# A change to a kernel

A Trainium2 kernel in raw Bass. Each change is traced through the code before it is run; then its result is given, and at the end why.

## The inputs

From the reference program:

~~~python
kernel_name = 'mk_decoder_preln_d2_seqx_r8_fa7af5'
~~~

The reference program's inputs, by name, type and shape:

~~~text
x: float32 [32, 64, 512]
ctx_4096: float32 [32, 64, 512]
mask_1x1xSxS2_ff0: float32 [1, 1, 64, 64]
mask_SxS2_bk0: bool [64, 64]
L0_attn_q_weight: float32 [512, 512]
L0_attn_q_scale: float32 [512]
L0_attn_k_weight: float32 [128, 512]
L0_attn_k_scale: float32 [128]
L0_attn_v_weight: float32 [128, 512]
L0_attn_v_scale: float32 [128]
L0_attn_o_weight: float32 [512, 512]
L0_attn_o_scale: float32 [512]
L0_xattn_Wq: float32 [4096, 512]
L0_xattn_Wk: float32 [1024, 512]
L0_xattn_Wv: float32 [1024, 512]
L0_xattn_Wo: float32 [512, 4096]
L0_xattn_q_norm_w: float32 [128]
L0_xattn_k_norm_w: float32 [128]
L0_ffn_c1_w: float32 [16, 512]
L0_ffn_c2_w: float32 [1792, 16]
L0_ffn_w1: float32 [1792, 512]
L0_ffn_w2t: float32 [1792, 512]
L1_attn_Wqkv: float32 [512, 544]
L1_attn_Wo: float32 [512, 512]
L1_xattn_w_q: float32 [512, 512]
L1_xattn_w_k: float32 [128, 512]
L1_xattn_w_v: float32 [128, 512]
L1_xattn_w_out: float32 [512, 512]
L1_ffn_weight: float32 [512, 512]
L1_ffn_lora_A: float32 [8, 512, 16]
L1_ffn_lora_B: float32 [8, 16, 512]
L1_ffn_gw1: float32 [32, 512]
L1_ffn_gb1: float32 [32]
L1_ffn_ln_gamma: float32 [32]
L1_ffn_ln_beta: float32 [32]
L1_ffn_gw2: float32 [8, 32]
L1_ffn_gb2: float32 [8]
~~~

## The kernel

This version passes the check below. Parts that the changes do not touch are left out, as marked.

~~~python
from contextlib import ExitStack
import numpy as np
import concourse.bass as bass
from concourse import mybir
F32 = mybir.dt.float32
F32R = mybir.dt.float32r
U8 = mybir.dt.uint8
ALU = mybir.AluOpType
ACT = mybir.ActivationFunctionType
AX_X = mybir.AxisListType.X
P = 128
D = 512
KC = D // P
TOK = 2048
TILES = TOK // P
ST = 4
STOK = ST * P
NST = TILES // ST
SEQ = 64
SB = STOK // SEQ
HD = 16
CH = P // HD
# ... lines 23 to 26 left out
        self.sem, self.base, self.per = sem, base, per
    def at(self, i, k):
        return i * self.per + (self.base + k)
    def before(self, i):
        return i * self.per + self.base
class Signals:
# ... lines 33 to 35 left out
    def get(self, name, per, passes, had=0):
        sig = Sig(self.sems[name], self.total[name] - had, per)
        self.total[name] += per * passes - had
        return sig
# ... lines 40 to 48 left out
    def sig(self, name, per=1, passes=NST, had=0):
        return self.signals.get(name, per, passes, had)
# ... lines 51 to 62 left out
        last = eng.matmul(out, a, b, start=(n == 0), stop=(n == len(steps) - 1))
    return last
def x_tile(X, i, t):
    at = i % NST if isinstance(i, int) else i
    return X[:, bass.ds((at * ST + t) * D, D)]
class LayerNorm:
    FIRST = {name: n + 1 for n, name in enumerate(
        ("stat0", "aggr0", "stat1", "aggr1", "inv0", "stat2", "aggr2", "inv1", "stat3", "aggr3", "inv2", "inv3"))}
    def __init__(self, mem, X, ident, eps, wrap=0, width=STOK, xn=None, by_tile=False, groups=NST, kept=None, had=False,
                 small=None):
# ... lines 73 to 93 left out
        self.turned = mem.sig("xn_turned", ST, groups, ST if had else 0)
# ... lines 95 to 136 left out
    def normed(self, eng, i, t):
        if t == 0:
            eng.wait_ge(self.stat.sem, self.stat.at(i, 2 * ST + 1))
            eng.wait_ge(self.turned.sem, self.turned.before(i))
# ... lines 141 to 146 left out
    def tensor_turn(self, eng, i, t, bank):
# ... lines 148 to 151 left out
        last.then_inc(self.turned.sem, 1)
# ... lines 153 to 156 left out
    def scalar_hi(self, eng, i, t, bank):
        eng.wait_ge(self.turned.sem, self.turned.at(i, t + 1))
        eng.activation(self._part(self.buffers(i)[0] if self.in_other else self.hi, t), bank[:, :].rearrange("p (k n) -> p k n", k=KC),
                       ACT.Copy).then_inc(self.hi_ready.sem, 1)
# ... lines 161 to 174 left out
def small_attention(nc, signals, kinds, X, consts, drams, prefix, early=None, out=None, lead=None):
    ident, eps, ones, headmask = consts["ident"], consts["eps"], consts["ones"], consts["headmask"]
    sign, pair = kinds == ("sign",), kinds == ("alibi", "cross")
    assert sign or pair
    NG = NST * len(kinds)
    kind = [kinds[i // NST] for i in range(NG)]
    NX = NG + (NST if pair else 0)
    NP = 2 * ST
    RING = 8
    LAG = 3
    PTS = 4
    LASTP = NP * NG
    plan = attention_plan(NG, pair)
    SLOTS = len(plan)
    with ExitStack() as ctx:
        mem = Memory(ctx, nc, prefix, signals)
# ... lines 191 to 205 left out
        qT = mem.sb("qT", [P, 2, KC, STOK])
        Kbd = mem.sb("Kbd", [P, 2, SB, 4, SEQ])
        vT = mem.sb("vT", [P, STOK])
        Vbd = mem.sb("Vbd", [P, 2, SB, 4, 2 * HD])
        T = mem.sb("T", [P, RING, CH, SEQ])
        mx = mem.sb("row_max", [P, 4, CH])
        rs = mem.sb("row_sum", [P, 2, 2 * CH])
        ri = mem.sb("row_inv", [P, 2, 2, CH])
        PT = mem.sb("PT", [P, PTS, 2, 2, P])
# ... lines 215 to 218 left out
        if sign:
# ... lines 220 to 232 left out
            EARLY = {2 * NP + n: n for n in range(3 * KC)}
        S = [mem.ps2(f"S{n}") for n in range(2)]
        G = [mem.ps(f"G{n}") for n in range(2)]
        TP = mem.ps("TP")
        O = mem.ps("O")
        n_small = 16 * (2 if sign else 4)
        small = mem.sig("small_landed", n_small, 1)
        w_landed = [mem.sig(f"weight_landed_{n}", 16, 1 if sign else 3, 16 if pair and n < 3 else 0) for n in range(4)]
        w_hi = mem.sig("weights_hi", 4 if sign else 27, 1, len(LEAD) if pair else 0)
        w_lo = mem.sig("weights_lo", 0 if sign else 25, 1, len(LEAD) if pair else 0)
# ... lines 243 to 253 left out
        PRE = 5 if sign else 2
        pre = mem.sig("prologue_vector", PRE, 1)
        pre_pool = mem.sig("prologue_pool", 7 if sign else 1, 1)
        def sig(name, per):
            return mem.sig(name, per, NG)
        k_done, kbd_ready = sig("k_product", 1), sig("kbd_ready", 1)
        q_done, q_ready = sig("q_product", KC), sig("q_ready", KC)
        vt_done, vt_ready = sig("vT_product", 1), sig("vT_ready", 1)
        v_done, v_ready = sig("v_turned", 1), sig("v_ready", 1)
        s_done = sig("scores", NP)
        s_read = sig("scores_read", 0 if sign else 2 * NP)
        summed = sig("vector_chain", NP)
        inv_ready = sig("inverse_sums", NP)
        norm_ready = sig("probabilities", 2 * NP)
        max_ready = sig("row_max_ready", 2 * NP)
        sub_ready = sig("shifted", 2 * NP)
        exp_ready = sig("exponentials", 2 * NP)
        t_done, pt_ready = sig("probs_turned", 2 * NP), sig("PT_ready", 2 * NP)
        pv_done = sig("values_product", NP)
        oh_ready, ol_ready = sig("oT_hi_ready", ST), sig("oT_lo_ready", ST)
        y_done = sig("y_product", ST)
        y_added = sig("y_added", ST * (2 if sign else 1))
        if pair:
            ctx_landed = mem.sig("ctx_landed", 32)
            cth_ready, ctl_ready = mem.sig("ctx_hi_ready", KC), mem.sig("ctx_lo_ready", KC)
        PK = lambda w: w[:, :, :]
        raws = [(rk, Wk), (rq, Wq), (rv, Wv), (ro, Wo)]
        if sign:
            pieces = {(0, name): (PK(raw), [PK(w[0])], n) for n, (name, (raw, w)) in enumerate(zip("kqvo", raws))}
            piece_order = [(0, name) for name in "kqvo"]
        else:
# ... lines 285 to 288 left out
            piece_order = [(0, name) for name in ("k", "q0", "q1", "q2", "q3", "v", "o0", "o1", "o2", "o3")]
            piece_order += [(1, name) for name in ("k", "q0", "v", "q1", "q2", "q3", "o0", "o1", "o2", "o3")]
            piece_order += [(2, name) for name in ("k", "q0", "v", "q1", "q2", "q3", "o")]
# ... lines 292 to 297 left out
        def weight_slots(s):
            found = [(1, name) for at, name in ((NP * 2 + 3, "k"), (NP * 2 + 4, "q0"), (NP * 2 + 5, "v"), (NP * 2 + 7, "q1"),
                                                (NP * 3 + 1, "q2"), (NP * 3 + 2, "q3"), (NP * 4 + 5, "o0"), (NP * 4 + 5, "o1"),
                                                (NP * 4 + 5, "o2"), (NP * 4 + 5, "o3")) if at == s]
            found += [(2, name) for at, name in ((NP * 6 + 3, "k"), (NP * 6 + 4, "q0"), (NP * 6 + 5, "v"), (NP * 6 + 6, "q1"),
# ... lines 303 to 343 left out
        def taken_early(s, part):
            if s >= SLOTS - 1 or s >= LASTP:
                return []
            rows = [item for item in filled(s, 1) if item[1][0] == "x"]
# ... lines 348 to 350 left out
            free = all(item in ys for item in filled(s, 0))
# ... lines 352 to 377 left out
        def _(eng):
# ... lines 379 to 399 left out
            else:
                for half in range(2):
                    eng.dma_start(table[half * SEQ:(half + 1) * SEQ, :, :, :, :], drams[0]["alibi"])\
                       .then_inc(small.sem, 16)
                    eng.dma_start(mraw[half * SEQ:(half + 1) * SEQ, :], drams[1]["mask"]).then_inc(small.sem, 16)
# ... lines 405 to 409 left out
                for i in range(NST, NG):
                    for half in range(2):
                        if i > NST or half > 0:
                            eng.wait_ge(cth_ready.sem, cth_ready.at(i - NST, 2 * half))
                            eng.wait_ge(ctl_ready.sem, ctl_ready.at(i - NST, 2 * half))
# ... lines 415 to 426 left out
        def _(eng):
            def keep(item):
# ... lines 429 to 440 left out
                elif name == "k":
                    eng.wait_ge(k_done.sem, k_done.at(i, 1))
                    for h in range(4):
                        m = headmask[:, h:h + 1]
                        last = eng.activation(Kbd[:, i % 2, :, h, :], bank[:, :].rearrange("p (b s) -> p b s", b=SB),
                                              ACT.Copy, scale=m)
                    last.then_inc(kbd_ready.sem, 1)
                elif name[0] == "q":
# ... lines 449 to 452 left out
                    eng.activation(qT[:, i % 2, c, :], bank[:, :], ACT.Copy,
                                   scale=qs[:, c:c + 1] if sign else HD ** -0.5).then_inc(q_ready.sem, 1)
                elif name == "vt":
                    eng.wait_ge(vt_done.sem, vt_done.at(i, 1))
                    eng.activation(vT[:, :], bank[:, :], ACT.Copy).then_inc(vt_ready.sem, 1)
                elif name == "vp":
# ... lines 459 to 461 left out
                    for e in range(2):
                        rows = slice(e * SEQ, (e + 1) * SEQ)
                        last = eng.activation(Vbd[rows, i % 2, :, :, e * HD:(e + 1) * HD],
                                              bank[rows, :].rearrange("p (b j d) -> p b j d", b=SB, j=4), ACT.Copy)
                    last.then_inc(v_ready.sem, 1)
            def exponent(u):
                eng.wait_ge(sub_ready.sem, sub_ready.at(0, u + 1))
                eng.activation(T[:, u % RING, :, :], T[:, u % RING, :, :], ACT.Exp).then_inc(exp_ready.sem, 1)
            def keep_PT(u):
# ... lines 471 to 477 stand in the diff
                eng.wait_ge(pv_done.sem, pv_done.at(0, 2 * n + 2))
                if n >= 2:
                    eng.wait_ge(y_done.sem, y_done.at(0, n - 1))
                eng.activation(oh[:, t % 2, :, :], O[:, :].rearrange("p (c n) -> p c n", c=KC), ACT.Copy,
                               scale=scp[:, KC + 1:KC + 2] if sign else 1.0).then_inc(oh_ready.sem, 1)
            def weight_hi(g, name):
                raw, w, n = pieces[g, name]
                eng.wait_ge(w_landed[n].sem, w_landed[n].at(g, 16))
                used = NST * g - 1
                if g > 0 and name == "k":
# ... lines 488 to 494 left out
                eng.activation(w[0], raw, ACT.Sign if sign else ACT.Copy).then_inc(w_hi.sem, 1)
# ... lines 496 to 499 left out
            def stage_context(i, k):
# ... lines 501 to 503 left out
                eng.activation(cth[:, k, :], craw[:, k % 2, :], ACT.Copy).then_inc(cth_ready.sem, 1)
# ... lines 505 to 530 left out
            for s in range(SLOTS):
# ... lines 532 to 551 left out
                if sign and s in EARLY:
                    n = EARLY[s]
                    eng.wait_ge(e_landed.sem, e_landed.at(0, 32 if n < 2 * KC else 48))
                    eng.activation(early_of[n][0], early_of[n][2], ACT.Copy).then_inc(e_hi.sem, 1)
# ... lines 556 to 565 left out
        def _(eng):
# ... lines 567 to 576 left out
            def shift(u):
                eng.wait_ge(max_ready.sem, max_ready.at(0, u + 1))
# ... lines 579 to 581 left out
            eng.memset(Vbd[:, :, :, :, :], 0.0).then_inc(pre_pool.sem, 1)
# ... lines 583 to 588 left out
            def add_chunks(n, dst, count):
                raw, _ = raws[n]
                eng.wait_ge(w_abs.sem, w_abs.at(0, n + 1))
                eng.tensor_tensor(dst, raw[:, 0, :], raw[:, 1, :], ALU.add).then_inc(pre_pool.sem, 1)
                eng.tensor_tensor(raw[:, 2, :], raw[:, 2, :], raw[:, 3, :], ALU.add).then_inc(pre_pool.sem, 1)
                eng.wait_ge(pre_pool.sem, pre_pool.at(0, count + 2))
                eng.tensor_tensor(dst, dst, raw[:, 2, :], ALU.add).then_inc(pre_pool.sem, 1)
            if sign:
# ... lines 597 to 599 left out
                def add_y(i, t):
                    eng.wait_ge(y_added.sem, y_added.at(i, 2 * t + 1))
                    xt = x_tile(X, i, t)
                    eng.tensor_tensor(xt, xt, ysc, ALU.add).then_inc(y_added.sem, 1)
# ... lines 604 to 618 left out
            else:
                for s in range(SLOTS):
                    if s < LASTP:
# ... lines 622 to 626 left out
                    if 0 < s < LASTP + 1:
# ... lines 628 to 634 left out
                    for i in range(NST, NG):
                        for k in stage_slots(i).get(s, ()):
                            stage_context(i, k)
                experts.pool_rest(eng)
        @block.vector
        def _(eng):
            count = [0]
            def step(ins):
                count[0] += 1
                ins.then_inc(pre.sem, 1)
# ... lines 645 to 658 stand in the diff
                    eng.wait_ge(sub_ready.sem, sub_ready.at(0, u - 3))
                eng.reduce_max(mx[:, u % 4, :], T[:, u % RING, :, :], AX_X).then_inc(max_ready.sem, 1)
# ... lines 661 to 674 stand in the diff
                eng.wait_ge(exp_ready.sem, exp_ready.at(0, 2 * s + 2))
                eng.reduce_sum(rs[:, s % 2, :], T[:, at:at + 2, :, :].rearrange("p u h s -> p (u h) s"), AX_X)\
                   .then_inc(summed.sem, 1)
                eng.wait_ge(summed.sem, summed.at(0, s + 1))
                if s >= 2:
                    eng.wait_ge(norm_ready.sem, norm_ready.at(0, 2 * s - 2))
                eng.reciprocal(ri[:, s % 2, :, :].rearrange("p u h -> p (u h)"), rs[:, s % 2, :])\
                   .then_inc(inv_ready.sem, 1)
            def low_o(n):
                t = n % ST
                eng.wait_ge(oh_ready.sem, oh_ready.at(0, n + 1))
                src = O[:, :].rearrange("p (c n) -> p c n", c=KC)
                if sign:
                    eng.scalar_tensor_tensor(ol[:, t % 2, :, :], src, scp[:, KC + 1:KC + 2],
                                             oh[:, t % 2, :, :].bitcast(F32), ALU.mult, ALU.subtract)\
                       .then_inc(ol_ready.sem, 1)
                else:
                    eng.tensor_tensor(ol[:, t % 2, :, :], src, oh[:, t % 2, :, :].bitcast(F32), ALU.subtract)\
                       .then_inc(ol_ready.sem, 1)
            def take(item):
# ... lines 695 to 708 left out
                elif name[0] == "y":
# ... lines 710 to 715 left out
                    else:
                        eng.tensor_tensor(xt, xt, bank[:, :], ALU.add).then_inc(y_added.sem, 1)
            def weight_sum(n, dst):
                raw, _ = raws[n]
                eng.wait_ge(w_abs.sem, w_abs.at(0, n + 1))
                eng.reduce_sum(dst[:, :], PK(raw).rearrange("p k n -> p n k"), AX_X).then_inc(w_sum.sem, 1)
# ... lines 722 to 802 left out
        def _(eng):
# ... lines 804 to 812 left out
            def make(item):
# ... lines 814 to 817 left out
                if item in had_by:
                    sig, count = freed(had_by[item])
                    eng.wait_ge(sig.sem, count)
                elif bank_no[item] >= len(G):
                    eng.wait_ge(s_read.sem, s_read.at(0, 2 * LASTP))
# ... lines 823 to 853 left out
                elif name == "vt":
# ... lines 855 to 859 left out
                elif name == "vp":
                    eng.wait_ge(vt_ready.sem, vt_ready.at(i, 1))
                    cols = ident[:, :].rearrange("p (j e d) -> p e j d", e=2, d=HD)
                    for b in range(SB):
                        for e in range(2):
                            last = eng.matmul(bank[e * SEQ:(e + 1) * SEQ, b * SEQ:(b + 1) * SEQ],
                                              vT[:, b * SEQ:(b + 1) * SEQ], cols[:, e, :, :], start=True, stop=True,
                                              tile_position=(0, e * SEQ))
                    last.then_inc(v_done.sem, 1)
                else:
                    t = int(name[1])
                    eng.wait_ge(oh_ready.sem, oh_ready.at(i, t + 1))
                    eng.wait_ge(ol_ready.sem, ol_ready.at(i, t + 1))
                    if i % NST == 0 and t == 0:
                        weights_ready(i, "o" if sign else "o3")
                    products(eng, bank[:, :], [((oh[:, t % 2, k, :], ol[:, t % 2, k, :]),
                                                part(Wo, lambda w: w[:, k, :])) for k in range(KC)])\
                        .then_inc(y_done.sem, 1)
            def scores(s):
                i, p = divmod(s, NP)
                t, half = divmod(p, 2)
                if p < 2:
                    eng.wait_ge(q_ready.sem, q_ready.at(i, 2 * half + 2))
                    eng.wait_ge(kbd_ready.sem, kbd_ready.at(i, 1))
                if s >= 2:
                    free = sub_ready if sign else s_read
# ... lines 886 to 899 stand in the diff
                if u >= 1:
                    eng.wait_ge(pt_ready.sem, pt_ready.at(0, u))
                for j in range(4):
                    last = eng.transpose(TP[:, j * P:(j + 1) * P], T[:, u % RING, 2 * j:2 * j + 2, :], ident[:, :])
                last.then_inc(t_done.sem, 1)
            def values(s):
                i, p = divmod(s, NP)
                t, half = divmod(p, 2)
                eng.wait_ge(pt_ready.sem, pt_ready.at(0, 2 * s + 2))
                if p == 0:
                    eng.wait_ge(v_ready.sem, v_ready.at(i, 1))
                if half == 0 and s >= 2:
                    eng.wait_ge(ol_ready.sem, ol_ready.at(0, s // 2))
                for b in range(2):
                    for r in range(2):
                        for g in range(2):
                            pair = 2 * r + g
# ... lines 917 to 923 stand in the diff
                eng.wait_ge(w_sum.sem, w_sum.at(0, 2))
                eng.wait_ge(pre_pool.sem, pre_pool.at(0, 4))
                for c in range(KC):
                    eng.matmul(O[:, c:c + 1], sum_q[:, c * P:(c + 1) * P], ones[:, 0:1], start=True, stop=True)
                eng.matmul(O[:, KC:KC + 1], sum_k[:, :], ones[:, 0:1], start=True, stop=True)
                eng.matmul(O[:, KC + 1:KC + 2], sum_v[:, :], ones[:, 0:1], start=True, stop=True)\
                    .then_inc(pre_pe.sem, 1)
            if sign:
                eng.wait_ge(constants.sem, constants.at(0, 32))
            for item in order[:len(first)]:
                make(item)
                if sign and item[1] == "q0":
                    sum_scales()
            for s in range(SLOTS):
                if LAG <= s < LASTP + LAG:
                    turn(2 * (s - LAG))
                if s < LASTP:
                    scores(s)
                if LAG + 1 <= s < LASTP + LAG + 1:
                    values(s - LAG - 1)
                for item in filled(s, 0):
                    make(item)
                if LAG <= s < LASTP + LAG:
                    turn(2 * (s - LAG) + 1)
                for item in filled(s, 1):
                    make(item)
            def free(n):
                sig, count = freed(last_in[n])
                eng.wait_ge(sig.sem, count)
            if pair:
                experts.tensor_rest(eng, TP, O, banks, free, lambda: weights_ready(NG, "o"))
LEAD = ("k", "q0", "q1", "q2", "q3", "v")
def attention_plan(groups, experts):
    n = 2 * ST
    plan = []
    for i in range(groups + 1):
# ... lines 960 to 962 left out
        if i == 0:
            a[0], b[0] = [(0, "q2")], [(0, "q3")]
            a[1], b[1] = [(0, "vt")], [(j, "x0"), (j, "x1")]
            a[2], b[2] = [(0, "vp")], [(j, "x2"), (j, "x3")]
            a[3], b[3] = [(j, "k")], [(j, "q0")]
        elif j < groups:
            b[0], b[1] = [(j, "x0"), (j, "x1")], [(j, "x2"), (j, "x3")]
            b[2], b[3] = [(j, "k")], [(j, "q0")]
        if j < groups:
            b[4], b[5], a[6], b[6], b[7] = [(j, "vt")], [(j, "q1")], [(j, "vp")], [(j, "q2")], [(j, "q3")]
            if not late:
                a[7] = [(i, "y0")]
        if later and i < groups:
            a[0] = [(i - 1, "y0")]
        if i > 0:
            for t in range(1, ST):
                if j < groups or experts:
                    a[2 * t - 1].append((i - 1, f"y{t}"))
                else:
                    b[2 * t - 2].append((i - 1, f"y{t}"))
        if j == groups and not experts:
            b[6].append((i, "y0"))
        if j == groups and experts:
            a[7] = [(i, "y0")]
# ... lines 987 to 991 left out
        at, y = n * groups, groups - 1
# ... lines 993 to 1014 left out
def sparse_ffn(nc, signals, X, consts, a, lead, nexts):
    NU = ST * NQ
    NORM = 6
    ROOMS = 3
    with ExitStack() as ctx:
        mem = Memory(ctx, nc, "ffn", signals)
# ... lines 1021 to 1032 left out
        I = [mem.ps(f"I{n}") for n in range(2)]
        H = [mem.ps(f"H{n}") for n in range(2)]
        TP = [mem.ps(f"TP{n}") for n in range(2)]
# ... lines 1036 to 1101 left out
        def _(eng):
            def high(n):
                r = n % ROOMS
                eng.wait_ge(landed[r].sem, landed[r].at(0, 16 * use(n)))
                eng.activation(pieces[n][2][0], raw(n), ACT.Copy).then_inc(w_hi.sem, 1)
            def keep_r(i):
                eng.wait_ge(r_done.sem, r_done.at(i, 1))
                eng.activation(rT[:, :], H[0][:, :], ACT.Copy).then_inc(r_ready.sem, 1)
            def next_high(name):
# ... lines 1111 to 1113 left out
                eng.activation(w[0], src, ACT.Copy).then_inc(next_hi.sem, 1)
# ... lines 1115 to 1120 left out
            def scalar_pass(i, more, fresh):
                for s in range(2, NU + 2):
# ... lines 1123 to 1135 left out
                    eng.activation(hh[:, u % 2, 0:n], TP[u % 2][:, 0:n], ACT.Copy).then_inc(hh_ready.sem, 1)
# ... lines 1137 to 1174 left out
        def _(eng):
# ... lines 1176 to 1179 left out
            def add_last_y(i, at):
                eng.wait_ge(o_done.sem, o_done.before(i))
                xt = x_tile(X, at, ST - 1)
                eng.tensor_tensor(xt, xt, Y[(ST - 1) % 2][:, :], ALU.add).then_inc(y_added.sem, 1)
            def vector_pass(i, more, fresh, before):
# ... lines 1185 to 1191 left out
                for s in range(NU + 3):
# ... lines 1193 to 1239 left out
                    if s - 8 == NQ * t and 0 <= t < ST - 1:
                        eng.wait_ge(o_done.sem, o_done.at(i, NQ * (t + 1)))
                        xt = x_tile(X, i, t)
                        eng.tensor_tensor(xt, xt, Y[t % 2][:, :], ALU.add).then_inc(y_added.sem, 1)
# ... lines 1244 to 1253 left out
        def second(eng, i, u, inside=None):
# ... lines 1255 to 1344 left out
class Experts:
# ... lines 1346 to 1351 left out
        self.tmp, self.rows, self.spread, self.tw = room["tmp"], room["rows"], room["spread"], room["weighted"]
        self.th, self.tl = room["hi"], room["lo"]
        at = {"landing": 0, "work": 0}
# ... lines 1355 to 1387 left out
        self.count = 0
# ... lines 1389 to 1416 left out
    def store(self, eng):
        rows = self.out.rearrange("(t p) d -> p t d", p=P)
# ... lines 1419 to 1426 left out
    def x_part(self, m, k, at=slice(0, STOK)):
# ... lines 1428 to 1467 left out
    def scalar_keep(self, eng, m, name, bank):
        if name == "ta":
            eng.wait_ge(self.a_done.sem, self.a_done.at(m, 1))
            eng.activation(self.tmp[:, m, :], bank[:, :], ACT.Copy, scale=1.0 / RANK).then_inc(self.a_kept.sem, 1)
        elif name == "ga":
# ... lines 1473 to 1475 left out
            eng.activation(self.rows[0:GW, m % 2, :], bank[0:GW, :], ACT.Copy).then_inc(self.r_kept.sem, 1)
        elif name == "gt":
            self.keep_hT(eng, 0, bank)
    def keep_hT(self, eng, b, bank):
# ... lines 1480 to 1483 left out
        eng.activation(self.hT[:, 0:n], bank[:, 0:n], ACT.Copy).then_inc(self.ht_kept.sem, 1)
# ... lines 1485 to 1494 left out
    def step(self, eng, ins):
        self.count += 1
        ins.then_inc(self.gch.sem, 1)
        eng.wait_ge(self.gch.sem, self.gch.at(0, self.count))
    def vector_take(self, eng, m, name, bank):
# ... lines 1500 to 1509 left out
        elif name[0] == "m":
# ... lines 1511 to 1513 left out
            eng.tensor_tensor(xt, xt, bank[:, :], ALU.add).then_inc(self.m_added.sem, 1)
# ... lines 1515 to 1680 left out
NG = 8
NH = 4
# ... lines 1683 to 1685 left out
def cross_attention(nc, signals, X, consts, a, early, room, lead):
    ident, eps = consts["ident"], consts["eps"]
    NU = 2
    ROWS = 2 * NH
# ... lines 1690 to 1692 left out
    QC = 32
# ... lines 1694 to 1698 left out
    with ExitStack() as ctx:
        mem = Memory(ctx, nc, "xat", signals)
        ch, cl, Wkv = early
        Wq, Wo, raw, raw_kv, PT, oh = (room[name] for name in ("Wq", "Wo", "raw", "raw_kv", "PT", "oh"))
        qT = mem.sb("qT", [P, NH, STOK])
# ... lines 1704 to 1706 left out
        T = mem.sb("T", [P, 2 * NU, ROWS, SEQ])
# ... lines 1708 to 1713 left out
        mx = mem.sb("row_max", [P, 2, ROWS])
# ... lines 1715 to 1722 left out
        G = [mem.ps(f"G{n}") for n in range(2)]
        S = [mem.ps(f"S{n}") for n in range(2)]
        TP = [mem.ps(f"TP{n}") for n in range(2)]
        OT = [mem.ps(f"OT{n}") for n in range(2)]
        Q = [TP[0], G[0], G[1], G[0]]
        O = [OT, G]
# ... lines 1729 to 1734 left out
        def sig(name, per):
            return mem.sig(name, per, PASSES)
# ... lines 1737 to 1750 left out
        q_done, q_ready = sig("q_product", 2 * NH), sig("q_ready", 2 * NH)
        ms_done, sq_ready = sig("sums_of_squares", 2 * NH), sig("squares_ready", 2 * NH)
        qrms_ready, rqt_done, rq_ready = sig("q_rms_ready", 2), sig("q_rms_turned", 2), sig("q_inv_rms", 2)
        U = 2 * NU
        s_done, s_read, biased = sig("scores", U), sig("scores_read", U), sig("biased", U)
        sub_ready, exp_ready = sig("shifted", U), sig("exponentials", U)
        inv_ready, norm_ready = sig("inverse_sums", U), sig("probabilities", U)
        t_done, pt_ready, pv_done = sig("probs_turned", U), sig("PT_ready", U), sig("values_product", U)
        oh_ready, ol_ready = sig("oT_hi_ready", 2 * U), sig("oT_lo_ready", 2 * U)
# ... lines 1760 to 1828 left out
        def _(eng):
# ... lines 1830 to 1838 left out
            def keep_kv(jp, m):
# ... lines 1840 to 1842 left out
                eng.activation(V[:, m, :], KB[m][:, 2 * P:], ACT.Copy).then_inc(v_ready.sem, 1)
# ... lines 1844 to 1855 left out
            def w1_high(n):
                eng.wait_ge(w1_landed[n % 3].sem, w1_landed[n % 3].at(0, 16 * (n // 3 + 1)))
                eng.wait_ge(q_done.sem, q_done.at(LAST, 2 * NH))
                eng.activation(w1_piece(n)[1][0], w1_piece(n)[0], ACT.Copy).then_inc(w1_hi.sem, 1)
# ... lines 1860 to 1862 left out
            for j in range(PASSES):
# ... lines 1864 to 1871 left out
                def exponent(n):
                    eng.wait_ge(sub_ready.sem, sub_ready.at(j, n + 1))
                    eng.activation(T[:, n, :, :], T[:, n, :, :], ACT.Exp).then_inc(exp_ready.sem, 1)
                def keep_PT(n):
                    eng.wait_ge(t_done.sem, t_done.at(j, n + 1))
                    bank = (TP if n < NU else S)[n % 2]
                    eng.activation(PT[:, n % 2, :, :], bank[:, :].rearrange("p (c n) -> p c n", c=4),
                                   ACT.Copy).then_inc(pt_ready.sem, 1)
                def keep_oT(n):
                    eng.wait_ge(pv_done.sem, pv_done.at(j, TURN[n]))
                    if n >= NU:
                        eng.wait_ge(y_done.sem, y_done.at(j, 2 * (TURN[n] - NU)))
                    for t in range(2):
                        eng.activation(o_part(oh, n, t), o_bank(n, t), ACT.Copy).then_inc(oh_ready.sem, 1)
                def project(st):
                    for h in range(NH):
# ... lines 1888 to 1892 left out
                        eng.activation(qT[:, h, :], Q[h][:, :], ACT.Copy).then_inc(q_ready.sem, 1)
# ... lines 1894 to 1926 left out
                eng.activation(Wo[0][:, :, :], raw[:, :, :], ACT.Copy).then_inc(wo_hi.sem, 1)
                if jp == PAIRS - 1:
                    keep_context(gg)
                if j == LAST:
                    eng.wait_ge(c_landed[0].sem, c_landed[0].at(0, 16))
                    eng.activation(C1[0], c1raw, ACT.Copy).then_inc(c_hi.sem, 1)
# ... lines 1933 to 1936 left out
                if gg == 0 and jp + 1 < PASSES // 2:
                    eng.wait_ge(wkv_landed.sem, wkv_landed.at(jp, 16))
                    eng.activation(Wkv[0][:, :, :], raw_kv[:, :, :], ACT.Copy).then_inc(wkv_hi.sem, 1)
# ... lines 1940 to 1947 left out
                if j == LAST - 1:
                    eng.wait_ge(c_landed[1].sem, c_landed[1].at(0, 16))
                    eng.wait_ge(kv_done.sem, kv_done.at(jp, KV))
                    eng.activation(C2, c2raw, ACT.Copy).then_inc(c_hi.sem, 1)
# ... lines 1952 to 1959 left out
        def _(eng):
# ... lines 1961 to 1967 left out
            for j in range(PASSES):
                jp, gg = divmod(j, 2)
                def bias(n):
                    eng.wait_ge(s_read.sem, s_read.at(j, n + 1))
# ... lines 1972 to 2007 left out
        def _(eng):
            def square_k(jp, m):
# ... lines 2010 to 2014 left out
                eng.reduce_sum(ksum[:, 2 * m:2 * m + 2], junk, AX_X).then_inc(k_summed.sem, 1)
# ... lines 2016 to 2032 left out
            for j in range(PASSES):
# ... lines 2034 to 2045 left out
                def take_scores(n):
                    st, u = divmod(n, NU)
                    eng.wait_ge(s_done.sem, s_done.at(j, n + 1))
                    eng.wait_ge(rq_ready.sem, rq_ready.at(j, st + 1))
                    scale = rq[:, st, u, :, :].rearrange("p h t -> p (h t)")
                    eng.tensor_tensor(T[:, n, :, :], S[u][:, :].rearrange("p (r s) -> p r s", s=SEQ),
                                      scale.unsqueeze(2).to_broadcast([P, ROWS, SEQ]), ALU.mult)\
                       .then_inc(s_read.sem, 1)
# ... lines 2054 to 2063 left out
                def low_oT(n):
                    for t in range(2):
                        eng.wait_ge(oh_ready.sem, oh_ready.at(j, 2 * TURN[n] - 1 + t))
                        eng.tensor_tensor(o_part(ol, n, t), o_bank(n, t), o_part(oh, n, t).bitcast(F32),
                                          ALU.subtract).then_inc(ol_ready.sem, 1)
                def add_y(m):
# ... lines 2070 to 2073 left out
                    eng.tensor_tensor(xt, xt, TP[m % 2][:, :], ALU.add).then_inc(y_added.sem, 1)
# ... lines 2075 to 2151 left out
        def _(eng):
# ... lines 2153 to 2173 left out
            for j in range(PASSES):
                hf, g = divmod(j, NG)
                jp, gg = divmod(j, 2)
                def head(st, h):
# ... lines 2178 to 2180 left out
                    elif h == 3:
                        eng.wait_ge(q_ready.sem, q_ready.at(j, st * NH + 2))
# ... lines 2183 to 2187 left out
                def q_squares(st, h):
# ... lines 2189 to 2191 left out
                    for t in range(ST):
                        last = eng.matmul(OT[1][t * QC:(t + 1) * QC, 0:P], sel[:, NH - 1 - h:NH - 1 - h + QC],
                                          sq[:, h, t * P:(t + 1) * P], start=(h == 0), stop=(h == NH - 1),
                                          tile_position=(0, t * QC))
# ... lines 2196 to 2201 left out
                def scores(n):
                    st, u = divmod(n, NU)
                    eng.wait_ge(q_ready.sem, q_ready.at(j, (st + 1) * NH))
                    if st == 0:
                        eng.wait_ge(s_read.sem, s_read.before(j))
                        eng.wait_ge(pt_ready.sem, pt_ready.before(j))
                        eng.wait_ge(kt_ready.sem, kt_ready.at(jp, 4))
                    else:
                        eng.wait_ge(s_read.sem, s_read.at(j, n - 1))
                    for t in range(2):
                        for h in range(NH):
                            for b in range(2):
                                tok = (2 * u + t) * P + b * SEQ
                                key = st * STOK + (2 * u + b) * P + t * SEQ
                                at = (h * 2 + t) * SEQ
                                last = eng.matmul(S[u][b * SEQ:(b + 1) * SEQ, at:at + SEQ],
                                                  qT[:, h, tok:tok + SEQ], kT[:, gg, key:key + SEQ],
                                                  start=True, stop=True)
                    last.then_inc(s_done.sem, 1)
                def turn_probs(n):
                    eng.wait_ge(norm_ready.sem, norm_ready.at(j, n + 1))
                    if n < NU:
                        eng.wait_ge(q_ready.sem, q_ready.at(j, NH + 1))
                        eng.wait_ge(sq_ready.sem, sq_ready.at(j, NH + 1))
                    else:
                        eng.wait_ge(s_read.sem, s_read.at(j, n + 1))
# ... lines 2228 to 2231 left out
                def values(n):
                    st, u = divmod(n, NU)
                    eng.wait_ge(pt_ready.sem, pt_ready.at(j, n + 1))
                    if n == 1:
                        eng.wait_ge(q_ready.sem, q_ready.at(j, 2 * NH))
                        eng.wait_ge(sq_ready.sem, sq_ready.at(j, 2 * NH))
                    elif n == 0:
                        eng.wait_ge(rq_ready.sem, rq_ready.at(j, 2))
                        eng.wait_ge(qrms_ready.sem, qrms_ready.at(j, 2))
                    else:
                        eng.wait_ge(ol_ready.sem, ol_ready.at(j, 2 * (TURN[n] - 2)))
                    for b in range(2):
                        at = slice(b * SEQ, (b + 1) * SEQ)
                        for t in range(2):
                            rows = slice(t * SEQ, (t + 1) * SEQ)
                            last = eng.matmul(
                                o_bank(n, t)[:, :, at], V[rows, (st * NU + u) * 2 + b, gg * P:(gg + 1) * P],
                                PT[rows, u, :, at], start=True, stop=True)
                    last.then_inc(pv_done.sem, 1)
                def output(m):
# ... lines 2252 to 2254 left out
                    eng.wait_ge(ol_ready.sem, ol_ready.at(j, n))
                    if m < 2:
                        eng.wait_ge(pt_ready.sem, pt_ready.at(j, m + 1))
# ... lines 2258 to 2268 left out
                eng.wait_ge(ol_ready.sem, ol_ready.before(j))
                if gg == 0:
                    eng.wait_ge(s_read.sem, s_read.before(j))
                    eng.wait_ge(pt_ready.sem, pt_ready.before(j))
# ... lines 2273 to 2310 left out
                eng.wait_ge(q_ready.sem, q_ready.at(j, NH))
# ... lines 2312 to 2331 left out
                for m in range(ST, 2 * ST):
                    output(m)
                    if j == LAST and m < ST + 2:
                        for t in (2 * (m - ST), 2 * (m - ST) + 1):
                            if t >= 2:
                                eng.wait_ge(nln.lo_ready.sem, nln.lo_ready.at(0, t - 1))
                            else:
                                eng.wait_ge(pt_ready.sem, pt_ready.at(j, U))
                            nln.tensor_turn(eng, 0, t, NB[t])
def more_arrays(v):
# ... lines 2342 to 2346 left out
    return {
# ... lines 2348 to 2354 left out
        "C_mask": v["mask_1x1xSxS2_ff0"].reshape(SEQ, SEQ),
        "w1T": lay(v["L0_ffn_w1"].T), "c1T": lay(in_quarters(c1.T).T), "c2T": in_quarters(v["L0_ffn_c2_w"].T),
# ... lines 2357 to 2359 left out
        "moe_W": lay(v["L1_ffn_weight"].T),
        "moe_A": lay(lora), "moe_gate": lay(v["L1_ffn_gw1"].T),
        "moe_B": v["L1_ffn_lora_B"].reshape(NE * RANK, D), "moe_gw2": on_diagonal(v["L1_ffn_gw2"].T),
# ... lines 2363 to 2365 left out
def in_quarters(x):
    out = np.zeros((4, P // 4, x.shape[1]), np.float32)
    out[:, :x.shape[0]] = x
    return out.reshape(P, x.shape[1])
def on_diagonal(x):
# ... lines 2371 to 2373 left out
    return out.reshape(ST * x.shape[0], ST * x.shape[1])
def lay(a):
    k, n = a.shape
    return np.ascontiguousarray(a.reshape(k // P, P, n).transpose(1, 0, 2))
def alibi_table():
    slopes = (2.0 ** (-2.0 ** (-(5 - 3)))) ** np.arange(1, 33, dtype=np.float64)
    slopes = slopes.astype(np.float32)
# ... lines 2381 to 2387 stand in the diff
SIGNALS = (
    "biased",
    "row_max_ready",
    "small_landed",
    "weight_landed_0",
    "weight_landed_1",
# ... lines 2394 to 2519 left out
def load_constants(nc, signals, X, consts, dram):
# ... lines 2521 to 2524 left out
    with nc.semaphore("constants_made") as made, nc.Block() as block:
# ... lines 2526 to 2531 left out
        def _(eng):
            eng.memset(consts["eps"][:, :], LN_EPS).then_inc(made, 1)
            eng.memset(consts["ones"][:, :], 1.0).then_inc(made, 1)
            begin(eng, 0)
            eng.wait_ge(made, 2)
# ... lines 2537 to 2545 left out
def decoder(nc, a, out):
    with ExitStack() as ctx:
# ... lines 2548 to 2550 left out
        X = sb("X", [P, TILES * D])
# ... lines 2552 to 2554 left out
        with ExitStack() as kept:
# ... lines 2556 to 2564 left out
            W, N, A = KC * D, KC * P, KC * QW
            landing, landing2 = shared("landing", W), shared("landing2", W + 2 * N)
            first = shared("rounded", 6 * W, F32R)
            with ExitStack() as kept3:
# ... lines 2569 to 2587 left out
                _, _, q0, q1, k0, k1, v0, v1, noh, nol = views(first, W, W, W, W, N, N, N, N, 2 * N, 2 * N)
                lead.update({"rq": by(ro), "rk": by(rk), "rv": by(rv), "Wq": [by(q0), by(q1)], "Wk": [by(k0), by(k1)],
                             "Wv": [by(v0), by(v1)], "oh": halves(noh), "ol": halves(nol)})
                q0, q1, o0, o1, oh = views(second, W, W, W, W, W)
                raw, PT = views(landing2, W, 2 * N)
# ... lines 2593 to 2634 left out
~~~

## The check

Each version is built for the chip and then run in the instruction-level simulator with its race detector on. The run must end, and the outputs must be finite and agree with the reference within bounds. A version can fail by a data race, a semaphore race, a deadlock, NaN or inf, wrong values, a read of memory that it has not written, or a refusal by the build. The simulator fills memory that was never written with NaN and refuses most reads of bytes that still belong to an earlier tile.

## Change 1, to the kernel above

~~~diff
--- before.py
+++ after.py
@@ -471,7 +471,7 @@
                 eng.wait_ge(t_done.sem, t_done.at(0, u + 1))
                 if u >= PTS:
                     eng.wait_ge(pv_done.sem, pv_done.at(0, (u - PTS) // 2 + 1))
-                eng.activation(PT[:, u % PTS, :, :, :], TP[:, :].rearrange("p (c g n) -> p c g n", c=2, g=2), ACT.Copy)\
+                eng.activation(PT[:, u % PTS, :, :, :], TP[:, :].rearrange("p (g c n) -> p g c n", c=2, g=2), ACT.Copy)\
                    .then_inc(pt_ready.sem, 1)
             def keep_o(n):
                 i, t = divmod(n, ST)
@@ -645,14 +645,18 @@
                 eng.wait_ge(pre.sem, pre.at(0, count[0]))
             def scores_of(u):
                 s, r = divmod(u, 2)
-                return S[s % 2][:, r * D:(r + 1) * D].rearrange("p (h s) -> p h s", h=CH)
+                return S[r][:, :].rearrange("p (g a h s) -> p a g h s", g=2, a=2, s=SEQ)[:, s % 2]
+            def by_pair(x):
+                return x.rearrange("p (g h) s -> p g h s", g=2)
+            def over_keys(x):
+                return by_pair(x.unsqueeze(2).to_broadcast([P, CH, SEQ]))
             def take_scores(u):
                 s, r = divmod(u, 2)
                 eng.wait_ge(s_done.sem, s_done.at(0, s + 1))
                 if u >= RING:
                     eng.wait_ge(t_done.sem, t_done.at(0, u - RING + 1))
                 extra = table[:, s % 2, r, :, :] if kind[s // NP] == "alibi" else mbias[:, :].unsqueeze(1).to_broadcast([P, CH, SEQ])
-                eng.tensor_tensor(T[:, u % RING, :, :], scores_of(u), extra, ALU.add).then_inc(s_read.sem, 1)
+                eng.tensor_tensor(by_pair(T[:, u % RING, :, :]), scores_of(u), by_pair(extra), ALU.add).then_inc(s_read.sem, 1)
             def find_max(u):
                 eng.wait_ge(s_read.sem, s_read.at(0, u + 1))
                 if u >= 4:
@@ -661,14 +665,13 @@
             def max_pair(s):
                 eng.wait_ge(s_done.sem, s_done.at(0, s + 1))
                 for u in (2 * s, 2 * s + 1):
-                    eng.reduce_max(mx[:, u % 4, :], scores_of(u), AX_X).then_inc(max_ready.sem, 1)
+                    eng.reduce_max(mx[:, u % 4, :].rearrange("p (g h) -> p g h", g=2), scores_of(u), AX_X).then_inc(max_ready.sem, 1)
             def shift_pair(s):
                 for u in (2 * s, 2 * s + 1):
                     eng.wait_ge(max_ready.sem, max_ready.at(0, u + 1))
                     if u >= RING:
                         eng.wait_ge(t_done.sem, t_done.at(0, u - RING + 1))
-                    eng.tensor_tensor(T[:, u % RING, :, :], scores_of(u),
-                                      mx[:, u % 4, :].unsqueeze(2).to_broadcast([P, CH, SEQ]),
+                    eng.tensor_tensor(by_pair(T[:, u % RING, :, :]), scores_of(u), over_keys(mx[:, u % 4, :]),
                                       ALU.subtract).then_inc(sub_ready.sem, 1)
             def invert(s):
                 at = 2 * s % RING
@@ -886,14 +889,15 @@
                     eng.wait_ge(free.sem, free.at(0, 2 * (s - 2) + 2))
                 for cc in range(2):
                     for b in range(2):
-                        for r in range(2):
-                            rows = slice(r * SEQ, (r + 1) * SEQ)
+                        for q in range(4):
+                            r, g = divmod(q, 2)
+                            rows = slice(q * 2 * HD, (q + 1) * 2 * HD)
                             tok = t * P + b * SEQ
-                            at = r * D + cc * 4 * SEQ
-                            last = eng.matmul(S[s % 2][b * SEQ:(b + 1) * SEQ, at:at + 4 * SEQ],
+                            at = g * D + (2 * half + cc) * 2 * SEQ
+                            last = eng.matmul(S[r][b * SEQ:(b + 1) * SEQ, at:at + 2 * SEQ],
                                               qT[rows, i % 2, 2 * half + cc, tok:tok + SEQ],
-                                              Kbd[rows, i % 2, 2 * t + b, :, :], start=True, stop=True,
-                                              tile_position=(r * SEQ, b * SEQ))
+                                              Kbd[rows, i % 2, 2 * t + b, 2 * g:2 * g + 2, :], start=True, stop=True,
+                                              tile_position=(q * 2 * HD, b * SEQ))
                 last.then_inc(s_done.sem, 1)
             def turn(u):
                 eng.wait_ge(norm_ready.sem, norm_ready.at(0, u + 1))
@@ -917,7 +921,7 @@
                             out = O[pair * 2 * HD:(pair + 1) * 2 * HD, :].rearrange("p (c n) -> p c n", c=KC)
                             last = eng.matmul(out[:, 2 * half:2 * half + 2, b * SEQ:(b + 1) * SEQ],
                                               Vbd[:, i % 2, 2 * t + b, pair, :],
-                                              PT[:, (2 * s + r) % PTS, :, g, b * SEQ:(b + 1) * SEQ],
+                                              PT[:, (2 * s + r) % PTS, g, :, b * SEQ:(b + 1) * SEQ],
                                               start=True, stop=True, tile_position=(0, pair * 2 * HD))
                 last.then_inc(pv_done.sem, 1)
             def sum_scales():
@@ -2381,7 +2385,7 @@
     q, k = np.arange(SEQ)[:, None, None], np.arange(SEQ)[None, None, :]
     t = slopes[None, :, None] * (k - q).astype(np.float32)
     t = np.where(k <= q, t, np.float32(-1e30)).astype(np.float32)
-    t = t.reshape(SEQ, 2, 2, 2, 4, SEQ).transpose(0, 1, 3, 2, 4, 5)
+    t = t.reshape(SEQ, 2, 2, 2, 2, 2, SEQ).transpose(0, 1, 3, 4, 2, 5, 6)
     return np.ascontiguousarray(t.reshape(SEQ, 2, 2, CH, SEQ))
 def by_member(a):
     return a.reshape(-1, CH, KC, HD).transpose(0, 2, 1, 3).reshape(-1, D)
~~~

### Trace

1. The diff by hunk.
 - `keep_PT`: the view of `TP` changes from `(c g n)` to `(g c n)`, so `PT` is laid out `[slot, g, c, n]`.
 - `scores_of`, `by_pair`, `over_keys`, `take_scores`: `S[s % 2]` bank r becomes `S[r]`, both banks, half `s % 2`. The `T`, `table` and `mbias` operands are split into g and h.
 - `max_pair`, `shift_pair`: the same views on `mx`, `T` and `S`.
 - `scores`: two 64-row tiles become four 32-row tiles q. The output is `S[r]`, column `g * D + (2 * half + cc) * 2 * SEQ`, 128 wide.
 - `values`: `PT` is indexed `g, :` instead of `:, g`.
 - `alibi_table`: the head axes are split and permuted differently.
 No semaphore, count or wait is altered.

2. Do the matmul operands pair the right heads? Row tile q holds partitions 32q to 32q+31, which are heads 2q and 2q+1 of a chunk of eight. The `k` branch fills `Kbd[:, i % 2, :, h, :]` under `headmask[:, h:h + 1]`. The old 64-row tile used all four h, so h counts heads within 64 rows. For q=0, g=0 takes h 0,1. For q=1, g=1 takes h 2,3. For q=3, r=1, g=1 takes h 2,3. The skipped blocks would multiply masked zeros only. The contents of `headmask` are in lines left out, but the old use already implies them. Tile position `(32q, 64b)` agrees with the operand rows and with output rows `b * SEQ`.

3. Where do scores land? The four q go to (S0, bank 0), (S0, bank 1), (S1, bank 0), (S1, bank 1). Since `D` is 512 fp32, each `g * D` is a 2 KiB bank. Within a bank, half=0 has columns 0–127 (cc=0) and 128–255 (cc=1). Half=1 has 256–383 and 384–511. No output crosses a bank. Different row tiles never share a bank, which is the Trainium skill's PSUM rule for row tiles, so that suspicion closes at `at = g * D + ...` together with `S[r]`.

4. Does `scores_of` read that layout? For u=0, s=0, r=0: `S[0]` as (g=2, a=2, h=4, s=64), a=0, gives columns 0–255 of both banks, ordered (g, cc, j, key). For u=3, s=1, r=1: `S[1]`, a=1, columns 256–511 of both. `NP` is 8, so `s % 2` equals `half`, also at the last slot. Shapes are [P,2,4,64] against `T` split from 8 into 2×4, 512 elements per partition as before. `reduce_max` yields [P,2,4] into eight columns of `mx`. Only one tensor input is in PSUM. The `mbias` broadcast splits a zero-step dimension into two zero steps. These forms close as consistent.

5. Do later stages keep the head order? `T` is now ordered (g, cc, j). `turn` takes pairs `2 * j:2 * j + 2`, so block j is g*2+cc. `keep_PT` reads `(g c n)` and `values` reads `PT[..., g, :, ...]`, supplying c as two chunks to `out[:, 2 * half:2 * half + 2, ...]`. Pair = 2r+g still selects `Vbd`. Sums and inverses are per `T` row, so they permute together.

6. Does the alibi table follow? The old axes were (q, half, cc, r, four, key), transposed to (half, r, cc, four). The new ones split four into g, j and permute to (half, r, g, cc, j), then reshape to `CH`. This equals the `T` order. No wrong value arises from the mapping.

7. What orders writes to `S` against reads? `scores(s)` waits, when `s >= 2`, for `free.at(0, 2 * (s - 2) + 2)`, with `free = sub_ready if sign else s_read`. For s=2 this is 2, both reads of slot 0. For s=9 it is 16, the reads of slot 7. For s = LASTP−1 it is the reads of slot LASTP−3. The same half of the same banks is rewritten two slots later, so byte for byte the data is protected.

8. Is protection of bytes enough? Before, slot s owned the pair `S[s % 2]` and slot s+1 the other pair, so Vector reading slot s−1 and TensorE writing slot s met in no bank. Now each slot writes all four banks, in one half. Vector reads slot 0, columns 0–255, in `shift_pair(0)` or `take_scores(0)`, on all partitions once `s_done` is 1. `scores(1)` writes columns 256–511 of those very banks on partitions 0–63 and 64–127, hence in all quadrants. For s=1 the `s >= 2` wait does not apply. Its `q_ready.at(i, 4)` and `kbd_ready` waits name increments made by ScalarE in `keep`, not by Vector.

9. Does another TensorE wait order it? In the slot loop, before `scores(s)`, stands `turn(2 * (s - LAG))`, which waits for the probabilities of slot s−3. At s=10 that is slot 7, and `free` is also at slot 8. Neither covers slot 9, whose reads begin at `s_done` 10, the increment that ends `scores(9)`. `values(s - 5)` of the preceding trip waits for still older slots. The `make` items between may delay TensorE, and some of their waits are in lines left out. The printed ones concern their own banks, `v` and `y` data. In `sign`, Vector reads each score twice (`max_pair`, `shift_pair`), so the window is long.

10. Is a half-bank disjoint access safe? The Trainium skill's PSUM page says a TensorE write and a VectorE read in the same bank and 32-partition quadrant at once collide even on disjoint columns, and that hardware does not stall. It tells authors to guard by bank × quadrant, not address. `start=True` clears written bits over the whole bank, but each score group is one matmul, so no accumulation is lost there. The conflict itself remains open at the `2 * (s - 2) + 2` wait.

11. Are the remaining places sound? After the slots, `make` on an `S` bank waits `s_read.at(0, 2 * LASTP)`, all reads. `PT` keeps its size and its `pv_done` wait. No circular wait is added, and semaphore totals are unchanged because only the final matmul increments `s_done`; matmuls complete in program order.

12. Weighing: layout, legality and counts close. The single fault is that adjacent slots now share all four score banks while the wait still frees slot s−2. It can arise from s=1 and recurs at every slot in which TensorE reaches `scores(s)` before Vector finishes slot s−1. The forecast is a PSUM bank conflict between the score matmuls and Vector's reads. The chance of passing rests on hidden waits separating them.

Verdict before the run: it fails with a data race (chance of passing: 30 in 100).

### Result

The version failed with a data race.

~~~text
PsumBankConflict: PSUM bank conflict (core 0): PE WRITE(gqa_S0) and the earlier DVE READ(gqa_S0) both use PSUM bank 0, partitions 0-31, and nothing orders them: the earlier instruction is DVE instruction #44 and engine PE is only synchronized with DVE instructions through #36.
Prior Instruction I-1035 : DVE TensorTensor wait:S[row_max_ready]>=2 out=[dt.float32@gqa_T_set:[[4096, 128], [1, 512]]] in=[dt.float32@gqa_S0_set:[[1024, 128], [512, 2], [1, 256]], dt.float32@gqa_row_max_set:[[32, 128], [1, 8], [0, 64]]] op=AluOpType.subtract  update:S[shifted]++1
Current Instruction I-1710 :  PE Matmult wait:S[kbd_ready]>=2 out=[dt.float32@gqa_S0_set+256:[[1024, 64], [1, 128]]] in=[dt.float32@gqa_Kbd_set:[[4096, 32], [1, 128]], dt.float32@gqa_qT_set+1024:[[4096, 32], [1, 64]]] start_tensor_calc=True stop_tensor_calc=True tile_size=(32, 64) tile_position=(0, 0) 
~~~

## Trying a fix

Step 8 found it: DVE #44 is `shift_pair(0)` reading `gqa_S0` columns 0–255; PE, synchronized through #36, writes `gqa_S0+256` in `scores(1)`. Wanted: a wait for slot s−1's reads from s=1. All eight banks are assigned, so four distinct row-tile banks leave no alternate set.

~~~diff
--- before.py
+++ after.py
@@ -885,7 +885,7 @@
                     eng.wait_ge(q_ready.sem, q_ready.at(i, 2 * half + 2))
                     eng.wait_ge(kbd_ready.sem, kbd_ready.at(i, 1))
-                if s >= 2:
+                if s >= 1:
                     free = sub_ready if sign else s_read
-                    eng.wait_ge(free.sem, free.at(0, 2 * (s - 2) + 2))
+                    eng.wait_ge(free.sem, free.at(0, 2 * s))
                 for cc in range(2):
                     for b in range(2):
~~~

The count `2 * s` covers both final reads of slot s−1 in either branch, so no score bank is written under a read. Those reads need `t_done` only up to 2s−8, while 2s−5 turns precede `scores(s)`. The new risk is deadlock: Vector's slot loop is left out, and a `max_pair(s)` placed before `shift_pair(s - 1)` would close a circle. Immediate shifting is likelier. No total changes, and the head layout already closed in the trace. Chance of passing: 83 in 100.

The patched version passed the check.

The pass confirms the patch in the simulator; it was not run on a chip. It is a cure: the wait covers both reads of slot s−1, and the four row tiles keep separate banks. It gives up TensorE writing slot s while Vector reads slot s−1. The forecast guessed at Vector's left-out slot loop; the pass shows no deadlock.

## Why change 1 failed

The deciding rule is in the Trainium skill's PSUM page: a TensorE write and a VectorE read of one bank and quadrant at the same time collide even on disjoint columns. Before the change, `S[s % 2]` gave adjacent slots separate banks, so a wait for the slot two back sufficed.

The page measures an error status and mostly wrong reads when the two overlap in time, so on a chip the result would be at risk wherever they do.

The trace in hindsight. Step 8 decided it: it named slot 1 against slot 0, with no `s >= 2` wait. Step 10 supplied the bank and quadrant rule. Both hold.

The failing run settles the doubt in steps 9 and 12 for this pair: no unprinted wait orders it. Step 2 inferred the contents of `headmask`, which stand in left-out lines, from its use in the old code, and step 9 could not see some `make` waits. At later slots the printed wait leaves the same gap, but the run stopped at the first conflict, and waits in left-out lines could order some of those pairs.

The failing run did not test the head order of steps 4 to 6. The patched version leaves that layout alone, and its pass bears the order out.

To carry over. When a PSUM layout changes so that successive slots use different columns of the same banks, recheck each free-slot wait by bank and quadrant, because a wait sized for alternating banks no longer covers the previous slot's reads.
